# A change to a kernel

A Trainium2 kernel in raw Bass. Each change is traced through the code before it is run; then its result is given, and at the end why.

## The inputs

The reference program's inputs, by name, type and shape:

~~~text
L0_attn_x: float32 [8, 256, 128]
L0_attn_wq: float32 [1024, 128]
L0_attn_w_kv_down: float32 [64, 128]
L0_attn_w_k_up: float32 [1024, 64]
L0_attn_w_v_up: float32 [1024, 64]
L0_attn_wo: float32 [128, 1024]
L0_ffn_gate_w: float32 [128, 8]
L0_ffn_gate_b: float32 [8]
L0_ffn_w1: float32 [8, 128, 512]
L0_ffn_b1: float32 [8, 512]
L0_ffn_w2: float32 [8, 512, 128]
L0_ffn_b2: float32 [8, 128]
~~~

## The kernel

This version passes the check below. Parts that the changes do not touch are left out, as marked.

~~~python
from contextlib import ExitStack
import numpy as np
import concourse.bass as bass
from concourse import mybir
F32 = mybir.dt.float32
F32R = mybir.dt.float32r
BF16 = mybir.dt.bfloat16
I32 = mybir.dt.int32
U32 = mybir.dt.uint32
ALU = mybir.AluOpType
ACT = mybir.ActivationFunctionType
X_AXIS = mybir.AxisListType.X
P = 128
B, S, C = 8, 256, 128
NT = B * S // P
H, HD = 16, 64
# ... lines 17 to 20 left out
NP = H // 2
NI = 2 * NG
E, FF = 8, 512
FB = FF // P
TOP_K = 2
NR = NT + E - 2
FW = FF + FB
LN_EPS = 1e-5
NEG = -1e30
SW = P + S
NQ = 4
TQ = NT // NQ
QW = TQ * P
# ... lines 34 to 40 stand in the diff
TWO_J = 20
COUNT_SLOT = 18
SCATTER_SLOT = 22
GATHER_SLOT = G_LEAD + 3
GATHER_ORDER = (10, 11, 0, 1, 2, 3, 12, 13, 4, 5, 6, 7, 8, 9, 14, 15)
FINALS = {48: 0, 51: 5, 53: 1, 54: 2, 56: 3, 59: 6, 61: 4}
# ... lines 47 to 59 stand in the diff
def host_constants():
    f = np.float32
    inv = (f(1.0) / f(10000.0) ** (np.arange(0, HD, 2, dtype=f) / f(HD))).astype(f)
    ang = np.arange(S, dtype=f)[None, :] * np.tile(inv, HPG)[:, None]
# ... lines 64 to 76 left out
def wait(eng, s, v):
    if not isinstance(v, int) or v > 0:
        eng.wait_ge(s, v)
def build(nc, x, wqT, w_dgT, w_kupT, w_vup, woT, gate_b, w1, b1, w2, b2,
          c_rot, c_ident, c_mask, c_before, c_expert, c_excl, c_incl, c_tile, out):
    with ExitStack() as ctx:
        def sb(name, shape, dt=F32):
            return ctx.enter_context(nc.sbuf_tensor(name, shape, dt))
        def sem(name):
            return ctx.enter_context(nc.semaphore(name))
        bank = [ctx.enter_context(nc.psum_tensor(f"bank{i}", [P, 512], F32)) for i in range(8)]
# ... lines 88 to 93 stand in the diff
        x_sb = sb("x_sb", [P, NT, C])
        xn = sb("xn", [P, NT, C])
# ... lines 96 to 98 left out
        rot = sb("rot", [P, 2, 2 * S])
        wq_h = sb("wq_h", [P, H * HD], F32R)
        wq_l = sb("wq_l", [P, H * HD], F32R)
# ... lines 102 to 106 left out
        ones16 = sb("ones16", [P, P], BF16)
        pos = sb("pos", [P, NT], U32)
        tile_e = sb("tile_e", [1, NR], I32)
        w1_sb = sb("w1_sb", [C, E * FW])
        w2_sb = sb("w2_sb", [P, FB, E, C])
        b2_all = sb("b2_all", [P, E * C])
        rot_out = sb("rot_out", [P, 2, 2, 2 * S])
# ... lines 114 to 124 stand in the diff
        gated = sb("gated", [P, 2 * C])
        res = sb("res", [P, 2, 2 * C])
# ... lines 127 to 129 left out
        z = sb("z", [P, NR, C])
# ... lines 131 to 216 left out
        scattered = sem("scattered")
# ... lines 218 to 222 left out
        masked_ready = sem("masked_ready")
        corner_read = sem("corner_read")
        exp_done = sem("exp_done")
        rden_ready = sem("rden_ready")
        probs_ready = [[sem(f"probs_ready{i}{k}") for k in range(2)] for i in range(2)]
        probsT_done = sem("probsT_done")
        probsT_ready = sem("probsT_ready")
        pv_done = sem("pv_done")
        ctx_ready = sem("ctx_ready")
        y_step = sem("y_step")
        y_read = sem("y_read")
# ... lines 234 to 239 stand in the diff
        hid_ready = sem("hid_ready")
# ... lines 241 to 245 left out
        g_in = [sem(f"g_in{b}") for b in range(B)]
        rows = (slice(0, P), slice(P, SW))
        w_part = [slice(i * S, (i + 1) * S) for i in range(W_PARTS)]
        def program(start, slot, couple, finish, experts):
            start()
            for g in range(B * NP):
                if g == G_LEAD:
                    finish(LEAD - 1)
                    experts()
                if not coupled(g):
                    slot(g)
                elif g % 2 == 0:
# ... lines 258 to 270 stand in the diff
        def latents_to(u):
            t0, t1 = TURNS[u]
            return (bank[1], y_bank, w_bank, w_bank, w_bank)[u][0:DW, 0:(t1 - t0) * P]
# ... lines 274 to 277 left out
        def over_tiles(eng, step):
# ... lines 279 to 284 left out
            step(NR - 2, 0)
            step(NR - 1, 1)
        def experts_of(engine, first, count):
            return nc.values_load_multi_w_load_instructions(
                tile_e[0:1, bass.ds(first, count)], engines=[engine], min_val=0, max_val=E - 1)[1]
        def has(t, lead):
# ... lines 291 to 296 stand in the diff
        def _(sp):
            def place(n):
                sp.wait_ge(staged_ready, 2 * n + 2)
                wait(sp, scores_done, 2 * n + 2 - NP)
                for pair in range(2):
                    p = 2 * (n % NG) + pair
                    for half in range(2):
                        sp.dma_start(qk_sb[half::2, :, p, :],
                                     staged[HD * pair:HD * pair + HD, n % 2, half]).then_inc(qk_in[p], 16)
            def start():
                xv = x.rearrange("b (n p) c -> p (b n) c", p=P)
                def rows_in(u):
                    n = slice(*TURNS[u])
                    sp.dma_start(x_sb[:, n, :], xv[:, n, :]).then_inc(x_in[u], 16)
                rows_in(0)
                sp.dma_start(wq_in[:, 0:S], wqT[:, 0:S]).then_inc(wq_in_done[0], 16)
                rows_in(1)
                for i in range(1, 3):
                    c = slice(i * S, (i + 1) * S if i == 1 else H * HD)
                    sp.dma_start(wq_in[:, c], wqT[:, c]).then_inc(wq_in_done[i], 16)
                    sp.dma_start(wkup[:, c], w_kupT[:, c]).then_inc(wk_in[i], 16)
                    if i == 1:
                        sp.dma_start(rot[:], c_rot).then_inc(rot_in, 16)
                sp.dma_start(mask[:, 0:P], c_mask).then_inc(m_in, 16)
                sp.dma_start(mask[:, 2 * P:3 * P], c_mask).then_inc(m_in, 16)
# ... lines 322 to 330 left out
                for dst, src in ((cex[:], c_expert), (cexcl[:], c_excl), (cincl[:], c_incl),
                                 (cbef, c_before), (ctile[:], c_tile[0:1])):
                    sp.dma_start(dst, src).then_inc(c_in, 16)
            def expert_weights(k):
                if k == 0:
                    sp.wait_ge(wq_low, W_PARTS)
                    sp.wait_ge(wk_low, W_PARTS)
                    w1_view = w1_sb[:].rearrange("p (e f) -> p e f", e=E)
                    sp.dma_start(w1_view[:, :, FF:FW], b1).then_inc(f_in, 16)
                if k < 2:
                    w1_view = w1_sb[:].rearrange("p (e f) -> p e f", e=E)
                    half = slice(k * E // 2, (k + 1) * E // 2)
                    sp.dma_start(w1_view[:, half, 0:FF], w1.rearrange("e c f -> c e f")[:, half, :]).then_inc(f_in, 16)
                elif k < 4:
                    for i in range((k - 2) * FB // 2, (k - 1) * FB // 2):
                        sp.dma_start(w2_sb[:, i], w2.rearrange("e (k p) c -> k p e c", p=P)[i]).then_inc(f_in, 16)
                else:
                    sp.dma_start(b2_all[:], b2.rearrange("e c -> (e c)").rearrange("(a n) -> a n", a=1)
                                 .broadcast_to([P, E * C])).then_inc(fb_in, 16)
                    sp.wait_ge(zero_ready, 1)
                    sp.dma_start(sorted_x.rearrange("(j p) c -> p j c", p=P),
                                 zeros.unsqueeze(1).broadcast_to([P, NR, C])).then_inc(zero_out, 16)
            def store(k):
                b = FINAL_ORDER[k]
# ... lines 355 to 379 stand in the diff
            def experts():
                for q, n in enumerate((slice(0, Z_PART), slice(Z_PART, NR))):
                    sp.wait_ge(g_ready, q + 1)
                    sp.dma_start(sorted_g.rearrange("(j p) c -> p j c", p=P)[:, n, :], z[:, n, :]).then_inc(g_out, 16)
            program(start, slot, couple, finish, experts)
            for i in range(2):
                sp.wait_ge(out_done[i], 16 * B // 2)
        @block.gpsimd
        def _(pool):
            def rotated(m):
# ... lines 390 to 393 left out
                pool.tensor_tensor(staged[:, n % 2, :, m % 2, :], rot_out[:, m % 2, :, 0:S], rot_out[:, m % 2, :, S:2 * S],
                                   op=ALU.add).then_inc(staged_ready, 1)
            def scale(g):
                for i in range(2):
                    for k, c in enumerate(rows):
                        if scaler(g, i, k) == "pool":
# ... lines 400 to 406 stand in the diff
                    pool.wait_ge(zero_out, 16)
                    pool.wait_ge(pos_ready, 1)
                pool.indirect_dma_start(
                    out=sorted_x, out_offset=bass.IndirectOffsetOnAxis(ap=pos[:, n:n + 1], axis=0),
                    in_=xn[:, n, :], in_offset=None).then_inc(scattered, 16)
            def gather(n):
                pool.wait_ge(scattered, 16 * NT)
# ... lines 414 to 417 left out
            def rstd(u):
# ... lines 419 to 422 left out
                else:
                    pool.tensor_tensor(rstd_all[:, n], veps[:, n], halfneg[:, n], op=ALU.pow).then_inc(pool_step, 1)
                    pool.wait_ge(pool_step, u - 1)
                    pool.tensor_tensor(shift_all[:, n], negmean[:, n], rstd_all[:, n], op=ALU.mult).then_inc(rstd_ready, 1)
# ... lines 427 to 430 left out
            def start():
                pool.memset(halfneg[:], -0.5)
                pool.memset(zeros, 0.0).then_inc(zero_ready, 1)
                pool.memset(mask[:, P:2 * P], 0.0).then_inc(zero_ready, 1)
# ... lines 435 to 445 left out
                    rotated(m)
# ... lines 447 to 453 stand in the diff
                for m in items(g):
                    rotated(m)
                if SCATTER_SLOT <= g < SCATTER_SLOT + NT:
                    scatter(g - SCATTER_SLOT)
# ... lines 458 to 472 stand in the diff
                    wait(pool, h_done, t - 1)
                    wait(pool, hid_ready, t - 1)
# ... lines 475 to 481 left out
                pool.wait_ge(f_in, 16 * (3 + FB))
# ... lines 483 to 489 stand in the diff
                    step(2 * m, 0)
                    step(2 * m + 1, 1)
            program(start, slot, couple, lambda b: None, experts)
        @block.vector
        def _(dve):
# ... lines 495 to 499 left out
            def rotate(m):
                dve.wait_ge(proj_done, m + 1)
                wait(dve, staged_ready, max(m - 1, 2) if m > 1 else 0)
                dve.tensor_tensor(rot_out[:, m % 2], bank_of(m)[:].unsqueeze(1).broadcast_to([P, 2, 2 * S]), rot[:],
                                  op=ALU.mult).then_inc(rope_done, 1)
            def row_max(g):
                dve.wait_ge(scores_done, g + 1)
                wait(dve, exp_done, 2 * g - 2)
# ... lines 508 to 530 stand in the diff
                    for k, c in enumerate(rows):
                        if scaler(g, i, k) == "vector":
# ... lines 533 to 539 stand in the diff
                dve.wait_ge(x_in[u], 16)
# ... lines 541 to 546 left out
            def variances(u):
# ... lines 548 to 550 left out
                dve.tensor_scalar(veps[:, n], mv[:, n, 1], LN_EPS, None, ALU.add).then_inc(var_ready, 1)
            def normalise(u, first=0, last=TQ):
                dve.wait_ge(rstd_ready, u + 1)
                for n in range(*TURNS[u])[first:last]:
                    dve.tensor_scalar(xn[:, n, :], x_sb[:, n, :], mv[:, n, 0:1], rstd_all[:, n:n + 1],
                                      ALU.subtract, ALU.mult).then_inc(xn_ready, 1)
# ... lines 557 to 573 left out
            def best(q):
                dve.wait_ge(lg_ready, q + 1)
                for k in range(q * TQ, (q + 1) * TQ):
                    last = dve.max(top[:, k, :], lg[:, k, :])
                then(last)
            def best_at(q):
                for k in range(q * TQ, (q + 1) * TQ):
                    last = dve.max_index(topi[:, k, :], top[:, k, :], lg[:, k, :])
# ... lines 582 to 650 left out
            def take_y(b):
                dve.wait_ge(y_step, NP * b + NP)
                dve.tensor_copy(y_keep[:, b, :], y_bank[:, 0:2 * C]).then_inc(y_read, 1)
            def finalise(b):
                k = FINAL_ORDER.index(b)
                dve.wait_ge(g_in[b], 32)
                g2 = gate[:, 2 * b:2 * b + 2, :].rearrange("p n c -> p (n c)")
                if b >= LEAD:
                    dve.wait_ge(y_step, NP * b + NP)
                    m = dve.tensor_tensor(gated[:], y_bank[:, 0:2 * C], g2, op=ALU.mult)
                    m.then_inc(y_read, 1)
                    dve.wait_ge(y_read, b + 1)
                else:
                    then(dve.tensor_tensor(gated[:], y_keep[:, b, :], g2, op=ALU.mult))
                wait(dve, out_done[k % 2], 16 * (k // 2))
                dve.tensor_tensor(res[:, k % 2], gated[:], x_sb[:, 2 * b:2 * b + 2, :].rearrange("p n c -> p (n c)"),
                                  op=ALU.add).then_inc(res_ready, 1)
# ... lines 668 to 675 stand in the diff
                    latents_low(g // 4 + 1)
                if g in (7, 11, 15):
# ... lines 678 to 686 stand in the diff
                    stats(2, 2, 4)
# ... lines 688 to 723 left out
                if g == COUNT_SLOT + 3:
# ... lines 725 to 756 stand in the diff
                    dve.wait_ge(tile_ready, 1)
            def experts():
                def turned_rows(t, i):
                    dve.wait_ge(xsT_done, t + 1)
                    wait(dve, h_done, t - 1)
# ... lines 762 to 765 left out
                def step_of(t, i):
# ... lines 767 to 770 left out
                    if has(t, 0):
                        dve.wait_ge(e_done, t + 1)
# ... lines 773 to 780 stand in the diff
        @block.scalar
# ... lines 782 to 802 stand in the diff
                for i in range(2):
# ... lines 804 to 814 stand in the diff
            def latents_high(u):
                act.wait_ge(latT_done, u + 1)
                act.copy(latT[0:LAT, tokens(u)], latents_to(u)[0:LAT, :]).then_inc(latT_high, 1)
            def logits_out(u):
                act.wait_ge(latT_done, u + 1)
                wait(act, lat_turned, u - 1)
                act.copy(lgT[LAT:DW, logits_at(u)], latents_to(u)[LAT:DW, :]).then_inc(lgT_ready, 1)
# ... lines 822 to 826 left out
            def normalise(u):
                act.wait_ge(rstd_ready, u + 1)
                for n in range(*TURNS[u])[0:2]:
                    act.activation(xn[:, n, :], x_sb[:, n, :], ACT.Identity, bias=shift_all[:, n:n + 1],
                                   scale=rstd_all[:, n:n + 1]).then_inc(xn_ready, 1)
            def query_high(i):
                c = w_part[i]
                act.wait_ge(wq_in_done[min(i, 2)], 16)
                act.mul(wq_h[:, c], wq_in[:, c], HD ** -0.5).then_inc(wq_high, 1)
            def key_high(i):
                c = w_part[i]
                act.wait_ge(wk_in[min(i, 2)], 16)
                act.copy(wk_h[:, c], wkup[:, c]).then_inc(wk_high, 1)
            def start():
# ... lines 841 to 856 left out
                act.copy(eye2[LAT:P, :], ident[LAT:P, LAT:P]).then_inc(eye_ready, 1)
# ... lines 858 to 863 left out
                for i in range(2):
                    act.copy(vo_sb[:, 4 * i:4 * i + 4, :].rearrange("p n c -> p (n c)"), bank[2 + i][:]).then_inc(vo_ready, 1)
# ... lines 866 to 868 left out
            def slot(g):
                if g in (4, 8, 12):
                    turned(g // 4 + 1)
                if g in (5, 9, 13):
                    latents_high(g // 4 + 1)
                if g in (7, 11, 15):
                    latents_copied(g // 4)
# ... lines 876 to 897 stand in the diff
                    logits_out(g // 4 + 1)
            def couple(g):
                if g == FIRST_DOUBLE:
# ... lines 901 to 929 stand in the diff
                        act.wait_ge(h_done, t + 2)
                        wait(act, e_done, t)
                        o = 1 - i
                        for k in range(FB):
                            a = act.activation(hidT[:, o, k, :], bank[4 + o][:, k * P:(k + 1) * P], ACT.Gelu,
                                               bias=w1_own[:, o, FF + k:FF + k + 1])
                        a.then_inc(hid_ready, 1)
                over_tiles(act, step)
# ... lines 938 to 944 stand in the diff
                (lh, ll), (rh, rl) = lhs, rhs
# ... lines 946 to 948 left out
            def project(m):
                b, n, g = m // NI, m % NI, m - AHEAD
                wait(pe, rope_done, m if m >= NI and g <= TWO_J else m - 1)
                if g == TWO_J + 1:
                    pe.wait_ge(cnt_read, 1)
                for half in range(2):
                    c = slice((2 * (n // 2) + half) * P, (2 * (n // 2) + half + 1) * P)
                    o, t = bank_of(m)[:, half * S:(half + 1) * S], slice(b * S, (b + 1) * S)
                    if n % 2 == 0:
                        last = split_matmul(o, (wq_h[:, c], wq_l[:, c]), (xnT_h[:, t], xnT_l[:, t]))
                    else:
                        pe.matmul(o, wk_h[:, c], latT[:, t], start=True, stop=False)
                        last = pe.matmul(o, wk_l[:, c], latT[:, t], start=False, stop=True)
                last.then_inc(proj_done, 1)
            def scores(g):
                p = g % NP
                pe.wait_ge(qk_in[p], 32 * (g // NP) + 32)
                wait(pe, masked_ready, 2 * g)
                for i, r in enumerate(half_rows):
                    pe.matmul(s_bank[i][:, P:SW], qk_sb[r, 0, p, P:S], qk_sb[r, 1, p, :], start=True, stop=True)
                for i, r in enumerate(half_rows):
                    m = pe.matmul(s_bank[i][:, 0:P], qk_sb[r, 0, p, 0:P], qk_sb[r, 1, p, 0:P], start=True, stop=True)
                m.then_inc(scores_done, 1)
            def scores_of_two(g):
                pe.wait_ge(masked_ready, 2 * g)
                for n in range(2):
                    p = (g + n) % NP
                    pe.wait_ge(qk_in[p], 32 * (g // NP) + 32)
                    for i, r in enumerate(half_rows):
                        pe.matmul(s_bank[i][:, n * S:(n + 1) * S], qk_sb[r, 0, p, P:S], qk_sb[r, 1, p, :], start=True, stop=True)
                pe.wait_ge(probsT_ready, 2 * (g - 2))
                for n in range(2):
                    p = (g + n) % NP
                    for i, r in enumerate(half_rows):
                        m = pe.matmul(t_bank[i][:, n * P:(n + 1) * P], qk_sb[r, 0, p, 0:P], qk_sb[r, 1, p, 0:P],
                                      start=True, stop=True)
                m.then_inc(scores_done, 2)
            def turn(g):
# ... lines 987 to 1006 stand in the diff
                    m = pe.matmul(o[r, :, P:S], lat_all[:, 2 * b + 1, :], probsT[:, pairs, i, S:SW], start=False, stop=True)
                m.then_inc(pv_done, 1)
            def output(g):
                b, p = g // NP, g % NP
                if p == 0:
                    wait(pe, y_read, b)
                if g == 0:
                    pe.wait_ge(lg_ready, 1)
                pe.wait_ge(ctx_ready, values_through(g))
                for i in range(2):
                    m = pe.matmul(y_bank[:, i * C:(i + 1) * C], ctxT[:, p, i * P:(i + 1) * P], vo_sb[:, p, :],
                                  start=(p == 0 and i == 0), stop=(p == NP - 1), skip_group_check=True)
                m.then_inc(y_step, 1)
# ... lines 1020 to 1048 left out
            def count_tokens():
# ... lines 1050 to 1058 left out
                for n in range(NT):
                    m = pe.matmul(w_bank[:, NT * E:(NT + 1) * E], ones16[:], hot16[:, n, :], start=False, stop=(n == NT - 1),
                                  skip_group_check=True)
                m.then_inc(cnt_done, 1)
            def value_output_weights(first, last):
                pe.wait_ge(w_in, 32)
                for h in range(first, last):
                    r = half_rows[h % 2]
                    m = pe.matmul(bank[2 + h // 8][r, (h // 2 % 4) * C:(h // 2 % 4 + 1) * C], wv_sb[r, h // 2, :],
# ... lines 1068 to 1076 stand in the diff
                pe.wait_ge(id_in, 16)
                turn_rows(0)
                keep_warm(4)
                latents(0)
                pe.wait_ge(wq_low, 1)
                project(0)
# ... lines 1083 to 1088 left out
                project(3)
# ... lines 1090 to 1093 left out
                pe.wait_ge(wq_low, 3)
                project(4)
# ... lines 1096 to 1115 stand in the diff
                    latents(g // 4 + 1)
                if g in (6, 10, 14):
# ... lines 1118 to 1144 stand in the diff
                    output(g - 3)
# ... lines 1146 to 1169 stand in the diff
                pe.wait_ge(f_in, 16 * (3 + FB))
                pe.wait_ge(rope_done, items(G_LEAD)[0])
                ids = [None] * 2
                def step(t, i):
                    o = 1 - i
                    if has(t, 1):
                        pe.wait_ge(xsT_ready, t + 2)
                        pe.wait_ge(w1_ready, t + 2)
                        wait(pe, hid_ready, t)
# ... lines 1179 to 1185 left out
                        ids[:] = experts_of(mybir.EngineType.PE, t, 2)
                    if has(t, 0):
# ... lines 1188 to 1194 stand in the diff
                            m = pe.matmul(bank[6 + i][:, 0:C], hidT[:, i, k, :],
                                          w2_sb[:, k, :, :].rearrange("p e c -> p (e c)")[:, bass.ds(e * C, C)],
                                          start=(k == 0), stop=(k == FB - 1))
                        m.then_inc(e_done, 1)
                for t in range(-1, NR):
                    step(t, t % 2)
            program(start, slot, couple, finish, experts)
# ... lines 1202 to 1228 left out
~~~

## The check

Each version is built for the chip and then run in the instruction-level simulator with its race detector on. The run must end, and the outputs must be finite and agree with the reference within bounds. A version can fail by a data race, a semaphore race, a deadlock, NaN or inf, wrong values, a read of memory that it has not written, or a refusal by the build. The simulator fills memory that was never written with NaN and refuses most reads of bytes that still belong to an earlier tile.

## Change 1, to the kernel above

~~~diff
--- before.py
+++ after.py
@@ -34,7 +34,7 @@
 DW = LAT + E
 LEAD = 5
 AHEAD = 6
-TWICE = (23, 38)
+TWICE = (23, 25)
 G_LEAD = LEAD * NP
 TURNS = ((0, 2), (2, 4), (4, 8), (8, 12), (12, 16))
 W_PARTS = NG
@@ -47,13 +47,19 @@
 FINAL_ORDER = tuple(FINALS.values()) + (7,)
 Z_PART = 18
 FIRST_DOUBLE = 3 * NP
-ALONE = tuple(range(FIRST_DOUBLE)) + (G_LEAD - 2, G_LEAD - 1, B * NP - 2, B * NP - 1)
+ALONE = tuple(range(FIRST_DOUBLE))
+LAST = B * NP - 2
+UNIT = FIRST_DOUBLE // 2
 def values_through(g):
     return sum(1 for n in range(g + 1) if n % 2 == 0 or n in ALONE)
 def coupled(g):
-    return FIRST_DOUBLE <= g < G_LEAD - 2 or G_LEAD <= g < B * NP - 2
+    return g >= FIRST_DOUBLE
 def corners_through(g):
-    return sum(1 for n in range(g + 1) if coupled(n - 2))
+    return sum(1 for n in range(min(g + 1, B * NP)) if coupled(n - 2))
+def scaled(g):
+    return g < FIRST_DOUBLE or g >= LAST
+def scaled_through(g):
+    return sum(1 for n in range(g + 1) if scaled(n))
 def items(g):
     ahead = [AHEAD + sum(t < n for t in TWICE) for n in (g, g + 1)]
     return range(g + ahead[0], min(g + 1 + ahead[1], B * NP))
@@ -88,6 +94,7 @@
         s_bank, t_bank, j_bank, w_bank, o_bank, y_bank = bank[0:2], bank[2:4], bank[4], bank[5], bank[6], bank[7]
         sorted_x = nc.dram_tensor("sorted_x", [NR * P, C], F32).ap()
         sorted_g = nc.dram_tensor("sorted_g", [NR * P, C], F32).ap()
+        share_rows = nc.dram_tensor("share_rows", [B * NP // 2, 2, 2, 2, P], F32).ap()
         ident = sb("ident", [P, P])
         eye2 = sb("eye2", [P, LAT], F32R)
         mask = sb("mask", [P, SW])
@@ -114,11 +121,14 @@
         staged = sb("staged", [P, 2, 2, 2, S])
         qk_sb = sb("qk_sb", [P, 2, NP, S])
         masked = sb("masked", [P, 2, 2, SW])
-        negmax = sb("negmax", [P, 2, 2, 2])
+        negmax = sb("negmax", [P, 4, 2, 2])
         rowsum = sb("rowsum", [P, 2, 2, 2])
-        rden = sb("rden", [P, 2, 2, 2])
+        rden = sb("rden", [P, 2, 2, 2, 2])
         pexp = sb("pexp", [P, 2, 2, SW])
         probs = sb("probs", [P, 2, 2, SW])
+        probs_flat = probs[:].rearrange("p n i s -> p (n i s)")
+        shares = probs_flat[:, 0:4 * S].rearrange("p (u n s) -> p u n s", u=2, n=2)
+        more_corners = probs_flat[:, 4 * S:4 * S + 4 * P].rearrange("p (n i s) -> p n i s", n=2, i=2)
         probsT = sb("probsT", [P, 4, 2, SW])
         ctxT = sb("ctxT", [P, NP, S])
         y_keep = sb("y_keep", [P, LEAD, 2 * C])
@@ -234,6 +244,9 @@
         res_ready = sem("res_ready")
         out_done = [sem(f"out_done{i}") for i in range(2)]
         xs_in = sem("xs_in")
+        xs_rest = sem("xs_rest")
+        row_out = sem("row_out")
+        row_in = [sem(f"row_in{i}") for i in range(2)]
         xsT_done = sem("xsT_done")
         xsT_ready = sem("xsT_ready")
         h_done = sem("h_done")
@@ -258,13 +271,16 @@
                     couple(g)
             finish(B - 1)
         def scaler(g, i, k):
-            busy = SCATTER_SLOT <= g - 1 < SCATTER_SLOT + NT or GATHER_SLOT <= g - 1 < GATHER_SLOT + NT
-            if g == 0 or g >= B * NP - 3:
-                return ("vector", "pool")[i]
-            return "pool" if k or not busy else ("vector", "scalar")[i]
+            return ("vector", "pool")[i] if g == 0 or g >= LAST else "pool"
         def take_turns(eng, g, i, k):
-            if g and scaler(g - 1, i, k) != scaler(g, i, k):
-                eng.wait_ge(probs_ready[i][k], g)
+            if g in (1, LAST):
+                eng.wait_ge(probs_ready[i][k], scaled_through(g - 1))
+        def scaled_to(g):
+            return (probs if g < FIRST_DOUBLE else pexp)[:, g % 2]
+        def corner(g, i):
+            if g % 4 < 2 or not coupled(g - 2):
+                return masked[:, g % 2, i, 0:P]
+            return more_corners[:, g % 2, i, :]
         def turned_to(u):
             t0, t1 = TURNS[u]
             return (bank[0], o_bank, w_bank, w_bank, w_bank)[u][:, 0:(t1 - t0) * P]
@@ -291,6 +307,8 @@
             return not isinstance(t, int) or 0 <= t + lead < NR
         def bank_of(m):
             return bank[4 + m % 2] if m < NI or m - AHEAD >= TWO_J else j_bank
+        def v_bank(g):
+            return s_bank[1] if g == G_LEAD - 2 else o_bank
         half_rows = [slice(HD * i, HD * i + HD) for i in range(2)]
         block = ctx.enter_context(nc.Block())
         @block.sync
@@ -355,25 +373,45 @@
                 sp.wait_ge(res_ready, k + 1)
                 sp.dma_start(out[b].rearrange("(n p) c -> p n c", p=P),
                              res[:, k % 2].rearrange("p (n c) -> p n c", c=C)).then_inc(out_done[k % 2], 16)
-            def load(first, last):
+            def load(first, last, landed):
                 sp.dma_start(z[:, first:last, :],
-                             sorted_x.rearrange("(j p) c -> p j c", p=P)[:, first:last, :]).then_inc(xs_in, 16)
+                             sorted_x.rearrange("(j p) c -> p j c", p=P)[:, first:last, :]).then_inc(landed, 16)
+            def rows_out(u):
+                sp.wait_ge(rden_ready, 2 * u + 2)
+                sp.dma_start(share_rows[u].rearrange("n i k p -> p (n i k)"),
+                             rden[:, u % 2].rearrange("p n i k -> p (n i k)"),
+                             allow_slow_non_contiguous=True).then_inc(row_out, 16)
+            def rows_back(u):
+                sp.wait_ge(row_out, 16 * (u - UNIT + 1))
+                if u < UNIT + 2:
+                    sp.wait_ge(probsT_done, 2 * FIRST_DOUBLE)
+                else:
+                    sp.wait_ge(ctx_ready, values_through(2 * u - 4))
+                for i in range(2):
+                    sp.dma_start(shares[HD * i:HD * i + HD, u % 2],
+                                 share_rows[u, :, i].rearrange("n k p -> n (k p)").unsqueeze(0)
+                                 .broadcast_to([HD, 2, S])).then_inc(row_in[u % 2], 16)
             def slot(g):
-                if g in FINALS:
-                    store(FINAL_ORDER.index(FINALS[g]))
-                if g == G_LEAD - 2:
-                    sp.wait_ge(scattered, 16 * NT)
-                    load(0, 4)
-                    sp.wait_ge(xs_in, 16)
-                    load(4, NR)
                 for m in items(g):
                     if m % 2:
                         place(m // 2)
                 if g in (1, 3, 5, 7, 9):
                     expert_weights(g // 2)
             def couple(g):
-                slot(g)
-                slot(g + 1)
+                if g == G_LEAD - 2:
+                    sp.wait_ge(scattered, 16 * NT)
+                    load(0, 4, xs_in)
+                if g < LAST:
+                    rows_out(g // 2)
+                    rows_back(g // 2)
+                for m in (*items(g), *items(g + 1)):
+                    if m % 2:
+                        place(m // 2)
+                if g == G_LEAD - 2:
+                    load(4, NR, xs_rest)
+                for n in (g, g + 1):
+                    if n in FINALS:
+                        store(FINAL_ORDER.index(FINALS[n]))
             def finish(b):
                 if b == B - 1:
                     store(B - 1)
@@ -400,7 +438,8 @@
                             take_turns(pool, g, i, k)
                             pool.wait_ge(rden_ready, g + 1)
                             wait(pool, probsT_done, 2 * g - 3 + i)
-                            pool.tensor_scalar(probs[:, g % 2, i, c], pexp[:, g % 2, i, c], rden[:, g % 2, i, k:k + 1],
+                            pool.tensor_scalar(scaled_to(g)[:, i, c], pexp[:, g % 2, i, c],
+                                               rden[:, g // 2 % 2, g % 2, i, k:k + 1],
                                                1.0, ALU.mult, ALU.mult).then_inc(probs_ready[i][k], 1)
             def scatter(n):
                 if n == 0:
@@ -447,7 +486,7 @@
                 scale(0)
                 rotated(AHEAD - 1)
             def slot(g):
-                if g + 1 < B * NP:
+                if scaled(g + 1):
                     scale(g + 1)
                 if g in (1, 5, 9):
                     rstd(2 + g // 4)
@@ -458,15 +497,17 @@
                 if GATHER_SLOT <= g < GATHER_SLOT + NT:
                     gather(GATHER_ORDER[g - GATHER_SLOT])
             def couple(g):
+                if g == LAST:
+                    scale(g + 1)
                 for n in range(g, g + 2):
-                    if n != G_LEAD:
-                        scale(n + 1)
                     for m in items(n):
                         rotated(m)
                     if SCATTER_SLOT <= n < SCATTER_SLOT + NT:
                         scatter(n - SCATTER_SLOT)
                     if GATHER_SLOT <= n < GATHER_SLOT + NT:
                         gather(GATHER_ORDER[n - GATHER_SLOT])
+                if g + 2 == LAST:
+                    scale(g + 2)
             def experts():
                 ids = [None] * 2
                 def own_weights(t, i):
@@ -483,7 +524,6 @@
                 ids[:] = experts_of(mybir.EngineType.Pool, 0, 2)
                 own_weights(0, 0)
                 own_weights(1, 1)
-                scale(G_LEAD + 1)
                 step(0, 0)
                 step(1, 1)
                 with pool.Fori(1, NR // 2 - 1) as m:
@@ -508,23 +548,27 @@
                 for i in range(2):
                     for k, c in enumerate(rows):
                         t = dve.tensor_tensor_reduce(masked[:, g % 2, i, c], s_bank[i][:, c], mask[:, c], -1.0, -NEG * 1e8,
-                                                     ALU.add, ALU.min, negmax[:, g % 2, i, k:k + 1])
+                                                     ALU.add, ALU.min, negmax[:, g % 4, i, k:k + 1])
                     t.then_inc(masked_ready, 1)
             def corner_max(g):
                 dve.wait_ge(scores_done, g + 1)
-                wait(dve, exp_done, 2 * g - 2)
+                dve.wait_ge(exp_done, 2 * g - 6)
                 for i in range(2):
-                    t = dve.tensor_tensor_reduce(masked[:, g % 2, i, 0:P], t_bank[i][:, g % 2 * P:(g % 2 + 1) * P], mask[:, 0:P],
-                                                 -1.0, -NEG * 1e8, ALU.add, ALU.min, negmax[:, g % 2, i, 0:1])
+                    t = dve.tensor_tensor_reduce(corner(g, i), t_bank[i][:, g % 2 * P:(g % 2 + 1) * P], mask[:, 0:P],
+                                                 -1.0, -NEG * 1e8, ALU.add, ALU.min, negmax[:, g % 4, i, 0:1])
                 t.then_inc(corner_read, 1)
             def rest_max(g):
+                dve.wait_ge(exp_done, 2 * g - 2)
                 for i in range(2):
                     dve.tensor_tensor_reduce(masked[:, g % 2, i, P:SW], s_bank[i][:, g % 2 * S:(g % 2 + 1) * S], mask[:, P:SW],
                                              -1.0, -NEG * 1e8, ALU.add, ALU.min,
-                                             negmax[:, g % 2, i, 1:2]).then_inc(masked_ready, 1)
+                                             negmax[:, g % 4, i, 1:2]).then_inc(masked_ready, 1)
             def denominators(g):
+                u = g // 2
                 dve.wait_ge(exp_done, 2 * g + 2)
-                dve.reciprocal(rden[:, g % 2].rearrange("p i k -> p (i k)"),
+                if u >= UNIT + 2:
+                    dve.wait_ge(row_out, 16 * (u - UNIT - 1))
+                dve.reciprocal(rden[:, u % 2, g % 2].rearrange("p i k -> p (i k)"),
                                rowsum[:, g % 2].rearrange("p i k -> p (i k)")).then_inc(rden_ready, 1)
             def scale(g):
                 for i in range(2):
@@ -533,7 +577,8 @@
                             take_turns(dve, g, i, k)
                             dve.wait_ge(rden_ready, g + 1)
                             wait(dve, probsT_done, 2 * g - 3 + i)
-                            dve.tensor_scalar(probs[:, g % 2, i, c], pexp[:, g % 2, i, c], rden[:, g % 2, i, k:k + 1],
+                            dve.tensor_scalar(scaled_to(g)[:, i, c], pexp[:, g % 2, i, c],
+                                              rden[:, g // 2 % 2, g % 2, i, k:k + 1],
                                               None, ALU.mult).then_inc(probs_ready[i][k], 1)
             def stats(u, first=0, last=TQ):
                 tiles = range(*TURNS[u])[first:last]
@@ -668,8 +713,6 @@
             def slot(g):
                 if 0 < g // NP < LEAD and g % NP == (2 if NP * (g // NP) < FIRST_DOUBLE else 3):
                     take_y(g // NP - 1)
-                if g in FINALS and FINALS[g] >= LEAD:
-                    finalise(FINALS[g])
                 if g in (4, 8, 12):
                     turned_low(g // 4 + 1)
                 if g in (5, 9, 13):
@@ -678,9 +721,7 @@
                     logits(g // 4)
                 if g + 2 < B * NP:
                     row_max(g + 2)
-                if g + 1 < B * NP:
-                    denominators(g + 1)
-                    scale(g + 1)
+                denominators(g + 1)
                 if g == 0:
                     stats(2, 0, 2)
                 if g == 1:
@@ -725,32 +766,50 @@
                     places()
                 if g == COUNT_SLOT + 4:
                     tile_experts()
-                if g in FINALS and FINALS[g] < LEAD:
-                    finalise(FINALS[g])
                 for m in items(g):
                     rotate(m)
+            def ctx_out(g):
+                u = g // 2
+                dve.wait_ge(pv_done, values_through(g))
+                dve.wait_ge(y_step, g + 2 - NP)
+                o, heads = v_bank(g)[:, 0:2 * S], ctxT[:, g % NP:g % NP + 2, :].rearrange("p n s -> p (n s)")
+                if scaled(g):
+                    dve.tensor_copy(heads, o).then_inc(ctx_ready, 1)
+                else:
+                    dve.wait_ge(row_in[u % 2], 32 * ((u - UNIT) // 2 + 1))
+                    dve.tensor_tensor(heads, o, shares[:, u % 2].rearrange("p n s -> p (n s)"),
+                                      op=ALU.mult).then_inc(ctx_ready, 1)
             def couple(g):
-                corner_max(g + 2)
-                corner_max(g + 3)
-                if g != G_LEAD:
-                    denominators(g + 1)
+                if g - 4 >= FIRST_DOUBLE and g not in (G_LEAD, G_LEAD + 2):
+                    ctx_out(g - 4)
+                if g < LAST:
+                    corner_max(g + 2)
+                    corner_max(g + 3)
+                denominators(g + 1)
+                if g == LAST:
                     scale(g + 1)
-                rest_max(g + 2)
+                if g < LAST:
+                    rest_max(g + 2)
                 for m in items(g):
                     rotate(m)
                 if (g + 1) // NP < LEAD and (g + 1) % NP == 3:
                     take_y((g + 1) // NP - 1)
                 if FINALS.get(g + 1, -1) >= LEAD:
                     finalise(FINALS[g + 1])
-                rest_max(g + 3)
-                denominators(g + 2)
-                scale(g + 2)
+                if g < LAST:
+                    rest_max(g + 3)
+                    denominators(g + 2)
+                if g + 2 == LAST:
+                    scale(g + 2)
                 for n in range(g, g + 2):
                     if FINALS.get(n, LEAD) < LEAD:
                         finalise(FINALS[n])
+                if g in (G_LEAD - 2, LAST):
+                    ctx_out(g - 2)
                 for m in items(g + 1):
                     rotate(m)
             def finish(b):
+                ctx_out(NP * b + NP - 2)
                 if b == B - 1:
                     finalise(b)
                 else:
@@ -773,8 +832,6 @@
                         dve.tensor_tensor(z[:, bass.ds(t, 1), :].rearrange("p a c -> p (a c)"), bank[6 + i][:, 0:C],
                                           b2_all[:, bass.ds(ids[i] * C, C)], op=ALU.add).then_inc(z_ready, 1)
                 turned_rows(0, 0)
-                denominators(G_LEAD + 1)
-                scale(G_LEAD + 1)
                 take_y(LEAD - 1)
                 over_tiles(dve, step_of)
             program(start, slot, couple, finish, experts)
@@ -782,21 +839,16 @@
         def _(act):
             def exponentials(g, i):
                 act.wait_ge(masked_ready, 2 * g + i + 1)
+                if g >= FIRST_DOUBLE + 2:
+                    act.wait_ge(probsT_done, 2 * g + i - 3)
+                    act.wait_ge(rden_ready, g - 1)
                 for k, c in enumerate(rows):
-                    wait(act, probs_ready[i][k], g - 1)
-                    e = act.activation(pexp[:, g % 2, i, c], masked[:, g % 2, i, c], ACT.Exp,
-                                       bias=negmax[:, g % 2, i, k:k + 1], scale=-1.0,
+                    if g < FIRST_DOUBLE + 2:
+                        wait(act, probs_ready[i][k], g - 1)
+                    e = act.activation(pexp[:, g % 2, i, c], masked[:, g % 2, i, c] if k else corner(g, i), ACT.Exp,
+                                       bias=negmax[:, g % 4, i, k:k + 1], scale=-1.0,
                                        accum_out=rowsum[:, g % 2, i, k:k + 1])
                 e.then_inc(exp_done, 1)
-            def scale(g):
-                for i in range(2):
-                    for k, c in enumerate(rows):
-                        if scaler(g, i, k) == "scalar":
-                            take_turns(act, g, i, k)
-                            act.wait_ge(rden_ready, g + 1)
-                            wait(act, probsT_done, 2 * g - 3 + i)
-                            act.mul(probs[:, g % 2, i, c], pexp[:, g % 2, i, c],
-                                    rden[:, g % 2, i, k:k + 1]).then_inc(probs_ready[i][k], 1)
             def turned_probs(g):
                 if g > 3:
                     act.wait_ge(pv_done, values_through(g - 4))
@@ -804,11 +856,9 @@
                     act.wait_ge(probsT_done, 2 * g + i + 1)
                     act.copy(probsT[:, g % 4, i, :], t_bank[i][:, 0:SW]).then_inc(probsT_ready, 1)
             def ctx_out(g):
-                n = 1 if g in ALONE else 2
                 act.wait_ge(pv_done, values_through(g))
-                wait(act, y_step, g + n - NP)
-                act.copy(ctxT[:, g % NP:g % NP + n, :].rearrange("p n s -> p (n s)"),
-                         o_bank[:, 0:n * S]).then_inc(ctx_ready, 1)
+                wait(act, y_step, g + 1 - NP)
+                act.copy(ctxT[:, g % NP, :], o_bank[:, 0:S]).then_inc(ctx_ready, 1)
             def turned(u):
                 act.wait_ge(xT_done, u + 1)
                 act.copy(xnT_h[:, tokens(u)], turned_to(u)).then_inc(xT_high, 1)
@@ -876,22 +926,11 @@
                 if g == COUNT_SLOT + 1:
                     act.wait_ge(cnt_done, 1)
                     act.copy(counts[:], w_bank[:, 0:(NT + 1) * E]).then_inc(cnt_read, 1)
-                more = g + 1 < B * NP and not coupled(g - 1)
-                if more:
-                    exponentials(g + 1, 0)
-                if g > 1 and g - 2 in ALONE:
+                exponentials(g + 1, 0)
+                if g > 1:
                     ctx_out(g - 2)
-                if g % 2 and g > 2 and g - 3 not in ALONE and g != B * NP - 1:
-                    ctx_out(g - 3)
-                if more:
-                    exponentials(g + 1, 1)
-                if g == B * NP - 2:
-                    ctx_out(g - 2)
-                if g == B * NP - 1:
-                    ctx_out(g - 1)
+                exponentials(g + 1, 1)
                 turned_probs(g)
-                if g + 1 < B * NP:
-                    scale(g + 1)
                 if g in (2, 6, 10):
                     normalise(g // 4 + 2)
                 if g in (5, 9, 13):
@@ -901,29 +940,19 @@
                     exponentials(g + 1, 0)
                     ctx_out(g - 2)
                     exponentials(g + 1, 1)
-                if g != G_LEAD:
-                    scale(g + 1)
                 turned_probs(g)
-                for i in range(2):
-                    exponentials(g + 2, i)
+                if g < LAST:
+                    exponentials(g + 2, 0)
+                    if g != G_LEAD - 2:
+                        exponentials(g + 2, 1)
                 turned_probs(g + 1)
-                scale(g + 2)
-                for i in range(2):
-                    exponentials(g + 3, i)
+                if g == G_LEAD - 2:
+                    exponentials(g + 2, 1)
+                if g < LAST:
+                    for i in range(2):
+                        exponentials(g + 3, i)
                 if g == FIRST_DOUBLE:
                     ctx_out(g - 1)
-                elif g != G_LEAD:
-                    ctx_out(g - 2)
-            def finish(b):
-                g = NP * b + NP
-                if g == G_LEAD:
-                    ctx_out(g - 2)
-                if g == G_LEAD:
-                    exponentials(g + 1, 0)
-                ctx_out(g - 1)
-                if g == G_LEAD:
-                    exponentials(g + 1, 1)
-                    scale(g + 1)
             def experts():
                 def step(t, i):
                     if has(t, 1):
@@ -938,7 +967,7 @@
                 for n in (slice(0, Z_PART), slice(Z_PART, NR)):
                     act.wait_ge(z_ready, n.stop)
                     act.activation(z[:, n, :], z[:, n, :], ACT.Silu, scale=float(TOP_K)).then_inc(g_ready, 1)
-            program(start, slot, couple, finish, experts)
+            program(start, slot, couple, lambda b: None, experts)
         @block.tensor
         def _(pe):
             def split_matmul(o, lhs, rhs, start=True, stop=True):
@@ -987,20 +1016,26 @@
                 wait(pe, corner_read, corners_through(g + 3 - g % 2))
                 for i in range(2):
                     wait(pe, probsT_ready, 2 * g + i - 1)
+                    if not scaled(g):
+                        pe.wait_ge(exp_done, 2 * g + i + 1)
                     for k in range(3):
-                        if k < 2:
-                            pe.wait_ge(probs_ready[i][k], g + 1)
-                        t = pe.transpose(t_bank[i][:, k * P:(k + 1) * P], probs[:, g % 2, i, k * P:(k + 1) * P], ident[:])
+                        if k < 2 and scaled(g):
+                            pe.wait_ge(probs_ready[i][k], scaled_through(g))
+                        t = pe.transpose(t_bank[i][:, k * P:(k + 1) * P],
+                                         (probs if g < FIRST_DOUBLE else pexp)[:, g % 2, i, k * P:(k + 1) * P], ident[:])
                     t.then_inc(probsT_done, 1)
             def values(g):
                 b = g // NP
                 if g == G_LEAD:
                     pe.wait_ge(z_ready, NR)
                 n = 1 if g in ALONE else 2
-                wait(pe, ctx_ready, values_through(g) - 1)
+                if v_bank(g) is o_bank:
+                    wait(pe, ctx_ready, values_through(g) - 1)
+                else:
+                    pe.wait_ge(masked_ready, 2 * g + 8)
                 pe.wait_ge(probsT_ready, 2 * (g + n))
                 pairs = slice(g % 4, g % 4 + n)
-                o = o_bank[:, 0:n * S].rearrange("p (n s) -> p n s", s=S)
+                o = v_bank(g)[:, 0:n * S].rearrange("p (n s) -> p n s", s=S)
                 for i, r in enumerate(half_rows):
                     pe.matmul(o[r, :, :], lat_all[:, 2 * b, :], probsT[:, pairs, i, 0:S], start=True, stop=False)
                 for i, r in enumerate(half_rows):
@@ -1068,9 +1103,9 @@
                                   wo_sb[r, h // 2, :], start=True, stop=True)
                 if last == H:
                     m.then_inc(vo_done, 1)
-            def keep_warm(n):
+            def keep_warm(n, o=y_bank):
                 for _ in range(n):
-                    pe.matmul(y_bank[:], ones16[:], ones16[:].unsqueeze(1).broadcast_to([P, 4, P]), start=True, stop=True)
+                    pe.matmul(o[:], ones16[:], ones16[:].unsqueeze(1).broadcast_to([P, 4, P]), start=True, stop=True)
             def start():
                 pe.wait_ge(hot_ready, 1)
                 keep_warm(13)
@@ -1096,20 +1131,19 @@
                 pe.wait_ge(lgT_ready, 1)
                 scores(0)
                 turn_latents(0)
+                keep_warm(4, o_bank)
                 scores(1)
                 pe.wait_ge(wk_low, 3)
                 project(5)
                 pe.wait_ge(vo_ready, 2)
                 pe.wait_ge(lat_copied, 1)
             def slot(g):
-                if g + 2 < B * NP:
-                    scores(g + 2)
+                scores(g + 2)
                 if g < 2:
                     wait(pe, wq_low if g == 0 else wk_low, 4)
                 for m in items(g)[:1]:
                     project(m)
-                if g < B * NP - 2:
-                    turn(g)
+                turn(g)
                 if g in (3, 7, 11):
                     turn_rows(g // 4 + 2)
                 if g in (4, 8, 12):
@@ -1118,27 +1152,20 @@
                     turn_latents(g // 4)
                 if g == COUNT_SLOT:
                     count_tokens()
-                if g in (G_LEAD - 2, B * NP - 2):
-                    output(g - 4)
-                if g > 2 and g - 3 not in ALONE:
-                    output(g - 3)
-                if g > 1 and g - 2 in ALONE:
+                if g > 1:
                     output(g - 2)
-                if g == B * NP - 1:
-                    output(g - 2)
-                if g > 0 and g - 1 in ALONE:
+                if g > 0:
                     values(g - 1)
-                if g > 1 and g % 2 == 0 and g - 2 not in ALONE:
-                    values(g - 2)
-                if g >= B * NP - 2:
-                    turn(g)
                 for m in items(g)[1:]:
                     project(m)
             def couple(g):
-                scores_of_two(g + 2)
-                for m in (*items(g), *items(g + 1)):
+                ahead = (*items(g), *items(g + 1))
+                if g < LAST:
+                    scores_of_two(g + 2)
+                for m in ahead[:2]:
                     project(m)
-                turn(g)
+                if ahead:
+                    turn(g)
                 if g == FIRST_DOUBLE:
                     output(g - 2)
                 elif g == FIRST_DOUBLE + 2:
@@ -1146,24 +1173,32 @@
                 elif g not in (G_LEAD, G_LEAD + 2):
                     output(g - 4)
                     output(g - 3)
+                if not ahead:
+                    turn(g)
+                if g == LAST:
+                    values(g - 2)
                 turn(g + 1)
+                for m in ahead[2:]:
+                    project(m)
                 if g == FIRST_DOUBLE:
                     values(g - 1)
-                elif g != G_LEAD:
+                elif g not in (G_LEAD, LAST):
                     values(g - 2)
+                if g == G_LEAD - 2:
+                    values(g)
             def turn_tile(t, i):
                 wait(pe, xsT_ready, t - 1)
                 pe.transpose(bank[i][:, 0:P], z[:, t, :], ident[:]).then_inc(xsT_done, 1)
             def finish(b):
                 g = NP * b + NP
+                output(g - 4)
+                output(g - 3)
                 if g == G_LEAD:
-                    output(g - 3)
-                output(g - 2)
-                values(g - 1)
-                if g == G_LEAD:
-                    pe.wait_ge(masked_ready, 2 * G_LEAD + 4)
                     pe.wait_ge(xs_in, 16)
                     turn_tile(0, 0)
+                else:
+                    values(g - 2)
+                output(g - 2)
                 output(g - 1)
             def experts():
                 pe.wait_ge(tile_ready, 1)
@@ -1188,7 +1223,7 @@
                         e = ids[i]
                         pe.wait_ge(hid_ready, t + 1)
                         if t == 1:
-                            pe.wait_ge(xs_in, 32)
+                            pe.wait_ge(xs_rest, 16)
                             pe.wait_ge(y_read, LEAD)
                         wait(pe, z_ready, t - 1)
                         for k in range(FB):
~~~

### Trace

1. Hunks in diff order.
- Constants: `TWICE`, `ALONE`, `coupled`, `scaled`, `LAST`=62, `UNIT`=12, `corners_through` capped at 64.
- Storage: DRAM `share_rows`; `negmax` gets 4 slots and `rden` gets 2x2; `shares` and `more_corners` alias `probs`.
- Semaphores: `xs_rest`, `row_out`, `row_in[2]`.
- Helpers: `scaler`, `take_turns`, `scaled_to`, `corner`, `v_bank` (bank 1 for g=38).
- SP: split loads, `rows_out`, `rows_back`, new couple order.
- Pool: scaling only for g<24 and 62, 63.
- DVE: maxima, denominators, and `ctx_out` with a multiply.
- ACT: new exponential waits, no scale, `ctx_out` only for g<24.
- PE: `turn` from `pexp`, `values` through `v_bank`, a new `keep_warm` on bank 6, new couple and finish orders.

2. Alias sizes. `probs` holds 2·2·384 = 1536 floats per partition. `shares` takes 0..1023 and `more_corners` 1024..1535, so the two are disjoint and fit. Both overlay scaled probabilities for g≤23, last read by turn(23). `rows_back` for u=12, 13 waits `probsT_done` 48, which is turn(23) finished. `corner_max(26)` writes `more_corners` after `scores_done` 27; `scores_of_two(26)` first waits `probsT_ready` 48, after the copies of turn(23). Both overlays start late enough.

3. Corner slots. g=24, 25 use `masked` through row_max; 26, 27 use `more_corners`; 28, 29 use `masked`; the period is 4. `corner_max(g)` waits `exp_done` 2g-6, so exp(g-4) is done: 46 for 26, 50 for 28. That covers `negmax[g%4]` too. The rest columns alternate by two, and `rest_max` now waits 2g-2 itself. Exp k=0 reads `corner(g, i)`, the same function as the writer.

4. Is `pexp` overwritten early once scaling is gone? exp(26,i) waits `probsT_done` 49+i, which is turn(24) of that i. `rden_ready` g-1 protects `rowsum`. exp(24), exp(25) wait `probs_ready` 23, 24, which scales 22 and 23 deliver. `turn` waits `exp_done` 2g+i+1 when unscaled. Every reuse has a wait.

5. `rden[u%2]`. denominators(28), u=14, waits `row_out` 16, so rows_out(12) has landed. For u=31 it waits 16·18, and units 12..29 are 18. For u=12, `exp_done` 50 implies `probs_ready`≥23, so scale(20), scale(21) have read the slot. Closed.

6. Share values. `rows_out` stores (n,i,k,p) from `rden[p,n,i,k]`. `rows_back` reads (k p) = query 0..255 for n, half i, into partitions 64i..64i+63. `values` writes `o[r,:,:]` with half i on the same partitions, pairs n, queries s. The multiplier matches element by element. DRAM read after write is covered by `sp.wait_ge(row_out, ...)`, as the Trainium skill's DMA page requires a completion wait between dependent DMAs.

7. Can `row_in` be met by the wrong DMA? Two DMAs add 32 per unit. `ctx_out(24)` waits 32 and `ctx_out(60)` waits 32·10, units 12,14..30. `rows_back(u)` waits `ctx_ready` `values_through(2u-4)`, hence the previous reader of that parity has finished. The wait is always for a full sum.

8. `ctx_ready` passes from ACT to DVE. values(24) waits 24, all of ACT's contexts, before `ctx_out(24)` can see its `pv_done` 25. The multiply has one PSUM input and one SBUF input, legal on VectorE by the Trainium skill's PSUM page. `y_step` g+2-8 frees both head slots of `ctxT`.

9. `TWICE`: items(23) = 29, 30; items(24) = 31; items(25) = 32, 33; later g+8. place(n) at couple g needs `scores_done` 2n-6; at 24, n=16 needs 26, delivered by scores(25) in slot 23. project(33) waits `rope_done` 32; DVE does rotate(31) after rest_max(26), and PE issued project(31) earlier. rotated(34) needs a staging slot freed by place(15), which SP reaches after rows_back(12); that depends only on denominator 25 and turn(23). No cycle is visible; the inner waits of `rotated` are left out.

10. Couple 38. PE: scores 40/41, project 46, 47, turn 38, output 34, 35, turn 39, values(36), values(38). values(38) writes bank 1 after `masked_ready` 84, so rest_max(41) has read it. DVE reaches rest_max(41) needing exp(39), then denominators(40) needing exp(40), which needs turn(38) only. `ctx_out(36)` then follows. ACT puts turned_probs(39) before exp(40,1), and turn(39) waits only turned_probs(38) and exp(39). This order completes.

11. Finish(4). output(36), output(37), turn_tile(0,0) into bank 0, already freed by the 84 wait. output(38) waits `ctx_ready` through 38, so bank 1 has been read before the experts use it. Bank 6 is freed likewise by output(36). `load(4, NR)` signals `xs_rest`, awaited at t=1 as the old `xs_in` 32 was. DVE `ctx_out(38)` needs rows_back(19), which depends on denominators(39) and `ctx_out(34)`, both earlier. Couples 40 and 42 skip contexts 36 and 38 on DVE, which are done; values(40) comes in couple 42 after `z_ready`.

12. Tail. Pool and DVE scale 62 in couple 60 after turn(60) (`probsT_done` 121, 122) and denominator 62. `take_turns` waits `scaled_through(61)` = 24; turn(62) waits 25, turn(63) waits 26. At turn(62) `corners_through` gives 38 and corners 26..63 number 38. PE couple 62 issues values(60) after `ctx_out(58)`; DVE does `ctx_out(60)`, then finish does 62 by copy. finalise(7) waits `y_step` 64, given by output(63).

13. finalise(5) in couple 50 waits `y_step` 48: outputs 46, 47 are in that couple and `ctx_out(46)` stands first on DVE. finalise(6) in couple 58 is the same with 54, 55. take_y(3) in couple 34 waits 32, outputs 30, 31. SP stores follow the DVE order 48, 51, 53, 54, 56, 59, 61.

14. `keep_warm(4, o_bank)` overwrites bank 6 in start. `turned_to(1)` uses that bank. The waits in `latents` and the target of `turn_latents(0)` are left out, so it cannot be shown either way; values(0) later writes with start=True, so no residue reaches the result.

15. `allow_slow_non_contiguous=True` marks a 4-byte-run store of 8 elements per partition; descriptors number about 1024 over 16 engines, far below 65,535. The Trainium skill does not say anything of that argument.

16. No printed line gives a fault. The riskiest new access is values(38) into bank 1, closed by `pe.wait_ge(masked_ready, 2 * g + 8)` and output(38)'s wait on `ctx_ready`. The remaining doubt is bank 6 in start. The forecast is a pass.

Verdict before the run: it passes the check (chance of passing: 79 in 100).

### Result

The version passed the check. It also gave the right result on a Trainium2 chip.

## Why change 1 passed

A near version deadlocked:

~~~text
DeadlockException: Deadlock detected!
simulate(): machine quiescent with 7 timeline(s) still parked — deadlock:
  The program has branches, so an instruction said to be still to come may never run.
  Core 0: PE is stuck at I-6835 (EventSemaphore, just before kernel.py:1024): corner_read (Sem165) is 38 and must be >= 40. Everything found on this core that adds to it has run; DVE I-7293 (ISA, kernel.py:557) is the last in program order.
[cut]
~~~

From that version to this one:

~~~diff
--- before.py
+++ after.py
@@ -56,5 +56,5 @@
     return g >= FIRST_DOUBLE
 def corners_through(g):
-    return sum(1 for n in range(g + 1) if coupled(n - 2))
+    return sum(1 for n in range(min(g + 1, B * NP)) if coupled(n - 2))
 def scaled(g):
     return g < FIRST_DOUBLE or g >= LAST
~~~

The near version broke in the last couple. The new `coupled(g)` returns `g >= FIRST_DOUBLE`, so it is true for 62, 63 and any larger number. `turn` waits on `corners_through(g + 3 - g % 2)`, whose argument is 65 for both 62 and 63. `corner_max` runs in `couple` only under `if g < LAST`, so the last calls are `corner_max(62)` and `corner_max(63)`. Each increments `corner_read` once, and items 26 to 63 give 38.

`range(min(g + 1, B * NP))` stops the count at item 63, so the wait is for 38. The near version's `range(g + 1)` also counted items 64 and 65, which do not exist, and asked for 40. Its message says just that: PE is stuck because `corner_read` "is 38 and must be >= 40", and everything found that adds to it has run. The rule, from code and message, is that a wait must not ask for more than all increments supply.

The kernel before the change had the unclamped sum too. There the old bound `g < B * NP - 2` in `coupled` kept 62 and 63, hence items 64 and 65, out of the count.

The trace in hindsight. The forecast was right. Step 12 decided it: "corners_through gives 38 and corners 26..63 number 38" recounts correctly, although the trace did not say that without the cap the wait would be 40. One step is false. Step 10 says exp(40) "needs turn(38) only"; `exponentials(40, i)` also waits for `masked_ready` 81 + i and `rden_ready` 39, and its second half stands behind `turned_probs(39)`, which needs turn(39). The same step says that turn(39) "waits only turned_probs(38) and exp(39)"; `turn` also waits for `corner_read`, there 16, which turn(38) has already waited for. The order still completes.

Steps 9 and 14 met left-out lines: the waits inside `rotated`, and those around bank 6 in `start`. The simulator pass shows no deadlock or race there in that run, and the chip run gave the right result.

To carry over. When a predicate that feeds a semaphore count loses its upper bound, evaluate the count at the last items, look-ahead included, and compare it with the increments that are really issued.
